# Moving the middle bf16 part of q, k and v from the Pool engine to the Activation engine, with a new split of the low-part work and a new chunk timetable for the feed-forward layer

A Trainium2 kernel in raw Bass, reviewed for correctness before it was run.

## The reference

~~~python
import numpy as np
import jax
import jax.numpy as jnp
def _softmax(x, axis=-1):
    return jax.nn.softmax(x, axis=axis)
def _gelu(x):
    return jax.nn.gelu(x, approximate=True)
def _silu(x):
    return jax.nn.silu(x)
def _sigmoid(x):
    return jax.nn.sigmoid(x)
def _layernorm(x, axis=-1, eps=1e-05):
    m = jnp.mean(x, axis=axis, keepdims=True)
    v = jnp.var(x, axis=axis, keepdims=True)
    return (x - m) / jnp.sqrt(v + eps)
def _scatter_add(tgt, idx, src, axis=0):
    return tgt.at[idx].add(src)
def _segment_sum(src, seg, n):
    return jax.ops.segment_sum(src, seg, n)
kernel_name = 'mk_cond_seq_d2_seqx_r4_830f2a'
def setup_inputs(seed: int=0):
    np.random.seed(seed)
    _w = jnp.asarray
    def _rec_inputs():
        import jax
        import jax.numpy as jnp
        _rk = jax.random.key(seed)
        x = 7.22e-05 + 1 * jax.random.normal(jax.random.fold_in(_rk, 1), (8, 512, 256), jnp.float32)
        _lenS = 512 - jax.random.randint(jax.random.fold_in(_rk, 7), (8,), 0, max(1, 512 // 4) + 1, jnp.int32)
        _lenS2 = 512 - jax.random.randint(jax.random.fold_in(_rk, 8), (8,), 0, max(1, 512 // 4) + 1, jnp.int32)
        cond_256 = -0.0209273 + 1.04763 * jax.random.normal(jax.random.fold_in(_rk, 11), (8, 64), jnp.float32)
        return (x, cond_256)
    x, cond_256 = _rec_inputs()
    def _L0_cond_setup():
        import jax, jax.numpy as jnp
        import numpy as np
        from math import sqrt
        D_MODEL = 256
        N_HEADS = 16
        D_T = 64
        D_HID = 4 * D_MODEL
        EPS = 1e-06
        def _rmsnorm(x):
            return x * jax.lax.rsqrt(jnp.mean(x * x, axis=-1, keepdims=True) + EPS)
        def _ada_rmsnorm(x, t, gamma_w, beta_w):
            gamma = (t @ gamma_w.T)[:, None, :]
            beta = (t @ beta_w.T)[:, None, :]
            return gamma * _rmsnorm(x) + beta
        def _attention(x, W_q, W_k, W_v, W_o):
            b, l, dm = x.shape
            d_head = dm // N_HEADS
            scale = sqrt(N_HEADS / dm)
            def split(y):
                return y.reshape(b, l, N_HEADS, d_head).transpose(0, 2, 1, 3)
            q = split(x @ W_q.T)
            k = split(x @ W_k.T)
            v = split(x @ W_v.T)
            attn = jax.nn.softmax(scale * jnp.einsum('bnqd,bnkd->bnqk', q, k), axis=-1)
            o = jnp.einsum('bnqk,bnkd->bnqd', attn, v)
            o = o.transpose(0, 2, 1, 3).reshape(b, l, dm)
            return o @ W_o.T
        def _swiglu(x, gate_w, hidden_w, out_w, out_b):
            return jax.nn.silu(x @ gate_w.T) * (x @ hidden_w.T) @ out_w.T + out_b
        key = jax.random.key(seed)
        ks = jax.random.split(key, 16)
        s = 0.02
        inp = {'x': jax.random.normal(ks[0], (4, 512, D_MODEL), dtype=jnp.float32), 't': jax.random.normal(ks[1], (4, D_T), dtype=jnp.float32), 'attn_gamma_w': jax.random.normal(ks[2], (D_MODEL, D_T), dtype=jnp.float32) * s, 'attn_beta_w': jax.random.normal(ks[3], (D_MODEL, D_T), dtype=jnp.float32) * s, 'W_q': jax.random.normal(ks[4], (D_MODEL, D_MODEL), dtype=jnp.float32) * s, 'W_k': jax.random.normal(ks[5], (D_MODEL, D_MODEL), dtype=jnp.float32) * s, 'W_v': jax.random.normal(ks[6], (D_MODEL, D_MODEL), dtype=jnp.float32) * s, 'W_o': jax.random.normal(ks[7], (D_MODEL, D_MODEL), dtype=jnp.float32) * s, 'attn_alpha_w': jax.random.normal(ks[8], (D_MODEL, D_T), dtype=jnp.float32) * s, 'ffn_gamma_w': jax.random.normal(ks[9], (D_MODEL, D_T), dtype=jnp.float32) * s, 'ffn_beta_w': jax.random.normal(ks[10], (D_MODEL, D_T), dtype=jnp.float32) * s, 'gate_w': jax.random.normal(ks[11], (D_HID, D_MODEL), dtype=jnp.float32) * s, 'hidden_w': jax.random.normal(ks[12], (D_HID, D_MODEL), dtype=jnp.float32) * s, 'out_w': jax.random.normal(ks[13], (D_MODEL, D_HID), dtype=jnp.float32) * s, 'out_b': jnp.zeros((D_MODEL,), dtype=jnp.float32), 'ffn_alpha_w': jax.random.normal(ks[14], (D_MODEL, D_T), dtype=jnp.float32) * s}
        return inp
    _L0_cond_all = _L0_cond_setup()
    _L0_cond_in = {k: v for k, v in _L0_cond_all.items() if k in ('attn_gamma_w', 'attn_beta_w', 'W_q', 'W_k', 'W_v', 'W_o', 'attn_alpha_w', 'ffn_gamma_w', 'ffn_beta_w', 'gate_w', 'hidden_w', 'out_w', 'out_b', 'ffn_alpha_w')}
    del _L0_cond_all
    def _L1_cond_setup():
        import jax, jax.numpy as jnp
        import numpy as np
        EPS = 1e-06
        def act_quant(x):
            scale = 127.0 / jnp.clip(jnp.max(jnp.abs(x), axis=-1, keepdims=True), 1e-05, None)
            return jnp.clip(jnp.round(x * scale), -128.0, 127.0) / scale
        def weight_quant(w):
            scale = 1.0 / jnp.clip(jnp.mean(jnp.abs(w)), 1e-05, None)
            return jnp.clip(jnp.round(w * scale), -1.0, 1.0) / scale
        key = jax.random.key(seed)
        k0, k1, k2, k3, k4 = jax.random.split(key, 5)
        B, S, D, FF, C = (4, 1024, 256, 1024, 64)
        return {'x': jax.random.normal(k0, (B, S, D), jnp.float32), 'cond': jax.random.normal(k1, (B, C), jnp.float32), 'norm_w': jax.random.normal(k2, (D, C), jnp.float32) * 0.02, 'up_w': jax.random.normal(k3, (2 * FF, D), jnp.float32) * 0.02, 'down_w': jax.random.normal(k4, (D, FF), jnp.float32) * 0.02}
    _L1_cond_all = _L1_cond_setup()
    _L1_cond_in = {k: v for k, v in _L1_cond_all.items() if k in ('norm_w', 'up_w', 'down_w')}
    del _L1_cond_all
    return {'x': x, 'cond_256': cond_256, 'L0_cond_attn_gamma_w': _L0_cond_in['attn_gamma_w'], 'L0_cond_attn_beta_w': _L0_cond_in['attn_beta_w'], 'L0_cond_W_q': _L0_cond_in['W_q'], 'L0_cond_W_k': _L0_cond_in['W_k'], 'L0_cond_W_v': _L0_cond_in['W_v'], 'L0_cond_W_o': _L0_cond_in['W_o'], 'L0_cond_attn_alpha_w': _L0_cond_in['attn_alpha_w'], 'L0_cond_ffn_gamma_w': _L0_cond_in['ffn_gamma_w'], 'L0_cond_ffn_beta_w': _L0_cond_in['ffn_beta_w'], 'L0_cond_gate_w': _L0_cond_in['gate_w'], 'L0_cond_hidden_w': _L0_cond_in['hidden_w'], 'L0_cond_out_w': _L0_cond_in['out_w'], 'L0_cond_out_b': _L0_cond_in['out_b'], 'L0_cond_ffn_alpha_w': _L0_cond_in['ffn_alpha_w'], 'L1_cond_norm_w': _L1_cond_in['norm_w'], 'L1_cond_up_w': _L1_cond_in['up_w'], 'L1_cond_down_w': _L1_cond_in['down_w']}
def reference(x, cond_256, L0_cond_attn_gamma_w, L0_cond_attn_beta_w, L0_cond_W_q, L0_cond_W_k, L0_cond_W_v, L0_cond_W_o, L0_cond_attn_alpha_w, L0_cond_ffn_gamma_w, L0_cond_ffn_beta_w, L0_cond_gate_w, L0_cond_hidden_w, L0_cond_out_w, L0_cond_out_b, L0_cond_ffn_alpha_w, L1_cond_norm_w, L1_cond_up_w, L1_cond_down_w):
    import jax
    import jax.numpy as jnp
    def _L0_cond_ref(x, t, attn_gamma_w, attn_beta_w, W_q, W_k, W_v, W_o, attn_alpha_w, ffn_gamma_w, ffn_beta_w, gate_w, hidden_w, out_w, out_b, ffn_alpha_w):
        import jax, jax.numpy as jnp
        import numpy as np
        from math import sqrt
        D_MODEL = 256
        N_HEADS = 16
        D_T = 64
        D_HID = 4 * D_MODEL
        EPS = 1e-06
        def _rmsnorm(x):
            return x * jax.lax.rsqrt(jnp.mean(x * x, axis=-1, keepdims=True) + EPS)
        def _ada_rmsnorm(x, t, gamma_w, beta_w):
            gamma = (t @ gamma_w.T)[:, None, :]
            beta = (t @ beta_w.T)[:, None, :]
            return gamma * _rmsnorm(x) + beta
        def _attention(x, W_q, W_k, W_v, W_o):
            b, l, dm = x.shape
            d_head = dm // N_HEADS
            scale = sqrt(N_HEADS / dm)
            def split(y):
                return y.reshape(b, l, N_HEADS, d_head).transpose(0, 2, 1, 3)
            q = split(x @ W_q.T)
            k = split(x @ W_k.T)
            v = split(x @ W_v.T)
            attn = jax.nn.softmax(scale * jnp.einsum('bnqd,bnkd->bnqk', q, k), axis=-1)
            o = jnp.einsum('bnqk,bnkd->bnqd', attn, v)
            o = o.transpose(0, 2, 1, 3).reshape(b, l, dm)
            return o @ W_o.T
        def _swiglu(x, gate_w, hidden_w, out_w, out_b):
            return jax.nn.silu(x @ gate_w.T) * (x @ hidden_w.T) @ out_w.T + out_b
        a_alpha = (t @ attn_alpha_w.T)[:, None, :]
        x = x + a_alpha * _attention(_ada_rmsnorm(x, t, attn_gamma_w, attn_beta_w), W_q, W_k, W_v, W_o)
        f_alpha = (t @ ffn_alpha_w.T)[:, None, :]
        return x + f_alpha * _swiglu(_ada_rmsnorm(x, t, ffn_gamma_w, ffn_beta_w), gate_w, hidden_w, out_w, out_b)
    def _L1_cond_ref(x, cond, norm_w, up_w, down_w):
        import jax, jax.numpy as jnp
        import numpy as np
        EPS = 1e-06
        def act_quant(x):
            scale = 127.0 / jnp.clip(jnp.max(jnp.abs(x), axis=-1, keepdims=True), 1e-05, None)
            return jnp.clip(jnp.round(x * scale), -128.0, 127.0) / scale
        def weight_quant(w):
            scale = 1.0 / jnp.clip(jnp.mean(jnp.abs(w)), 1e-05, None)
            return jnp.clip(jnp.round(w * scale), -1.0, 1.0) / scale
        scale = cond @ norm_w.T + 1.0
        ms = jnp.mean(x * x, axis=-1, keepdims=True)
        h = x * (scale[:, None, :] * jax.lax.rsqrt(ms + EPS))
        u = h @ up_w.T
        val, gate = jnp.split(u, 2, axis=-1)
        h = val * jax.nn.gelu(gate, approximate=False)
        hq = h + jax.lax.stop_gradient(act_quant(h) - h)
        wq = down_w + jax.lax.stop_gradient(weight_quant(down_w) - down_w)
        y = hq @ wq.T
        return y + x
    x = _L0_cond_ref(x, cond_256, L0_cond_attn_gamma_w, L0_cond_attn_beta_w, L0_cond_W_q, L0_cond_W_k, L0_cond_W_v, L0_cond_W_o, L0_cond_attn_alpha_w, L0_cond_ffn_gamma_w, L0_cond_ffn_beta_w, L0_cond_gate_w, L0_cond_hidden_w, L0_cond_out_w, L0_cond_out_b, L0_cond_ffn_alpha_w)
    x = _L1_cond_ref(x, cond_256, L1_cond_norm_w, L1_cond_up_w, L1_cond_down_w)
    return x
_drawn_inputs = setup_inputs
def setup_inputs(seed=0):
    import zlib
    import numpy as np
    out = dict(_drawn_inputs(seed))
    spreads = {'L0_cond_out_b': (0.0, 0.1)}
    factors = {}
    for name, (base, spread) in spreads.items():
        noise = np.random.default_rng([zlib.crc32(name.encode()), seed]).standard_normal(out[name].shape)
        drawn = base * np.exp(spread * noise) if base else spread * noise
        out[name] = jnp.asarray(drawn.astype(out[name].dtype))
    for name, factor in factors.items():
        out[name] = (out[name] * factor).astype(out[name].dtype)
    return out
~~~

## The kernel before

This version passed the check below.

Parts that the change does not touch are left out, as marked.

~~~python
from contextlib import ExitStack
import concourse.bass as bass
from concourse import mybir
F32 = mybir.dt.float32
F32R = mybir.dt.float32r
F16 = mybir.dt.float16
BF16 = mybir.dt.bfloat16
ALU = mybir.AluOpType
ACT = mybir.ActivationFunctionType
AX_X = mybir.AxisListType.X
P = 128
EPS = 1e-6
QUANT_EPS = 1e-5
ROUND = 12582912.0
P_SHIFT = 6.931471805599453
def build(nc, x, cond, w, out):
    B, S, D = x.shape
    C = cond.shape[1]
    F = w["gate_w"].shape[0]
    H = 16
    DH = D // H
    SCALE = (H / D) ** 0.5
    KD = D // P
    KF = F // P
    TT = S // P
    HT = P // DH
    NPART = 3
    KROWS = 6 * DH
    VW = NPART * DH + 1
    Q_PARTS = (0, 1, 2, 0, 1, 0)
    K_PARTS = (0, 0, 0, 1, 1, 2)
    NCH = 2 * KF
    HALF = S // 2
    STEPS = 2 * H
    T_SQ1, T_XN1, T_XT1, T_H1, T_HH1, T_HL1 = 1, 2, 3, 4, 5, 6
    T_QK, T_V = (7, 8, 10, 11), (12, 13)
    T_MAX = 18
    GROUP = 4
    T_TURN = [T_MAX + 2 * GROUP * (g + 1) for g in range(H // GROUP)]
    T_ST = T_MAX + 11
    T_PV = T_ST + 3
    T_OT = T_PV + STEPS + 1
    T_OP = (T_OT + 3, T_OT + 4)
    T_SQ2, T_XN2, T_XT2, T_H2, T_HH2, T_HL2 = [T_OT + n for n in (5, 7, 8, 9, 10, 11)]
    T_GH = [T_OT + 13 + n * 15 // 16 for n in range(NCH)]
    T_DOWN = [t + 2 for t in T_GH]
    T_BIAS = T_OT + 17
    assert T_DOWN[-1] + 1 < 3 * STEPS
    NP_BUF = 4
    ON_DVE = [6, 8, 10, 12, 14, 24]
    N_DVE = len(ON_DVE)
    N_POOL = STEPS - N_DVE
    KINDS = ("attn_gamma_w", "attn_beta_w", "ffn_gamma_w", "ffn_beta_w", "norm_w", "attn_alpha_w", "ffn_alpha_w")
    NSC = 5
    with ExitStack() as ctx:
        def sb(name, shape, dt=F32):
            return ctx.enter_context(nc.sbuf_tensor(name, shape, dt))
        def ps(name, shape, dt=F32):
            return ctx.enter_context(nc.psum_tensor(name, shape, dt))
        def sem(name):
            return ctx.enter_context(nc.semaphore(name))
        parts_d = nc.dram_tensor("parts_d", (B, 2, NPART, D, S), BF16).ap()
        v_d = nc.dram_tensor("v_d", (B, P, TT, H, VW), BF16).ap()
        shift_d = nc.dram_tensor("shift_d", (B, NPART, H * TT, P), BF16).ap()
        alpha_d = nc.dram_tensor("alpha_d", (B, 3 * D), F32).ap()
        x2_d = nc.dram_tensor("x2_d", (B, S, D), F32).ap()
        wqkv = [sb(f"wqkv{i}", [P, KD, 3 * D], F32R) for i in range(2)]
        wo = [sb(f"wo{i}", [P, KD, D], F32R) for i in range(2)]
        wgh = [sb(f"wgh{i}", [P, KD, 2 * F], F32R) for i in range(2)]
        wout = [sb(f"wout{i}", [P, KF, D], F32R) for i in range(2)]
        wup = wgh
        ident = sb("ident", [P, P], F32)
        ident_bf = sb("ident_bf", [P, P], BF16)
        ones = sb("ones", [P, P], F32)
        half_pow = sb("half_pow", [P, TT], F32)
        condr = sb("condr", [B, C])
        condT = sb("condT", [C, B])
        p32 = sb("p32", [P, NP_BUF, 2 * S])
        p32_flat = p32[:, :, :].rearrange("p n t -> p (n t)")
        n_cw = len(KINDS) * KD * C
        cw = p32_flat[:, 0:n_cw].rearrange("p (n k c) -> p n k c", n=len(KINDS), k=KD)
        cwT = p32_flat[0:C, n_cw:n_cw + len(KINDS) * D].rearrange("c (n d) -> c n d", n=len(KINDS))
        table = sb("table", [P, NSC * KD, B])
# ... lines 84 to 98 left out
        hs = [sb(f"hs{i}", [P, KD, S], F32R) for i in range(2)]
        qk3 = sb("qk3", [P, 2, NPART, S], BF16)
        v3 = sb("v3", [P, TT, H, VW], BF16)
        qst = sb("qst", [P, H, S], BF16)
        kst = sb("kst", [P, H, S], BF16)
# ... lines 104 to 145 left out
        XT_BANK, QK_BANK, V_BANK, OT_BANK, OP_BANK = (2, 0), (0, 1, 1, 2), (0, 2), (0, 1), (1, 2)
        Y_BANK = 2
# ... lines 148 to 162 left out
        def need(eng, name, per, b, k):
# ... lines 164 to 166 left out
            eng.wait_ge(s[name], v)
        def past(eng, b):
            if not isinstance(b, int):
                eng.sem_inc(s["past"], 1)
# ... lines 171 to 192 left out
        L_Q, L_QT, L_DOWN = 0, 1, 2
        def tiles_at(i, prev, here, nxt):
            def at(z, lag):
                n = (z - lag) // TT
# ... lines 197 to 205 left out
        WG = (groups(cols(raw_qkvo), 3 * KD, KD, wqkv)
# ... lines 207 to 209 left out
        WG_UP = groups(cols(raw_up), 2 * KF, KD, wup)
# ... lines 211 to 214 left out
        def _(sp):
            def need_sp(name, per, b, k):
                need(sp, name, per, b, k)
                past(sp, b)
# ... lines 219 to 230 left out
            def stack(b, tile):
# ... lines 232 to 234 left out
                for st, which, parts in ((qst, 0, Q_PARTS), (kst, 1, K_PARTS)):
                    for g, part in enumerate(parts):
                        sp.dma_start(st[g * DH:(g + 1) * DH, tile * HT:(tile + 1) * HT, :],
                                     parts_d[bass.ds(b, 1), which, part, tile * P:(tile + 1) * P, :].rearrange("o (h d) t -> d (o h) t", d=DH)).then_inc(s[f"stack{tile}_ld"], 16)
            def v_load(b, tile):
                need_sp("v_st", 16, b, 16)
                need_sp("pv_mm", STEPS, b - 1, HT * 2 * (tile + 1))
                h0 = tile * HT
                sp.dma_start(vst[:, :, h0:h0 + HT, :],
                             v_d[bass.ds(b, 1), :, :, h0:h0 + HT, :].rearrange("o p t h w -> p (o t) (h w)")).then_inc(s[f"v{tile}_ld"], 16)
            def shift(b, g):
                n0, n1 = g * GROUP * TT, (g + 1) * GROUP * TT
                need_sp("shift_c", 5 * (H // GROUP), b, 5 * (g + 1))
                sp.dma_start(shift_d[bass.ds(b, 1), :, n0:n1, :].rearrange("o n m t -> m (o n) t"), shift3[:, :, :]).then_inc(s["shift_st"], 16)
                need_sp("shift_st", 16 * (H // GROUP), b, 16 * (g + 1))
                need_sp("st_mm", 2 * STEPS, b - 1, 4 * GROUP * (g + 1))
                sp.dma_start(qst[KROWS:KROWS + NPART, g * GROUP:(g + 1) * GROUP, :],
                             shift_d[bass.ds(b, 1), :, n0:n1, :].rearrange("o n (h j) t -> (o n) h (j t)", h=GROUP)).then_inc(s["shift_ld"], 16)
            def store_parts(b, j):
                need_sp("qk_l", 2 * KD, b, j + 1)
                sp.dma_start(parts_d[bass.ds(b, 1), j % 2, :, (j // 2) * P:(j // 2 + 1) * P, :].rearrange("o n p t -> p (o n) t"),
                             qk3[:, j % 2, :, :]).then_inc(s[f"parts{j % 2}_st"], 16)
            def store_x2(b):
                need_sp("x2_", 2, b, 2)
                sp.dma_start(rows_of(x2_d, b), x1[:, :, :]).then_inc(s["x2_st"], 16)
            def iteration(i, prev, here, prep):
                last, nxt = i - 1, i + 1
                if not here and prev:
                    sp.wait_ge(s["st_mm"], 2 * STEPS * B)
                    sp.dma_start(raw_down.rearrange("p (r i) -> p r i", i=F), w["down_w"].rearrange("(r p) i -> p r i", p=P)).then_inc(s["raw_down_load"], 16)
                    sp.dma_start(raw_up, w["up_w"].rearrange("(r p) i -> p r i", p=P)).then_inc(s["raw_up_load"], 16)
                if prep:
                    need_sp("sq1", TT, nxt, 0)
                    need_sp("xn1", TT, nxt, 0)
                    sp.dma_start(xa[:, :, :], rows_of(x, nxt)).then_inc(s["xa_load"], 16)
                if not isinstance(i, int) or i >= 2:
                    store_x2(i - 2)
                if prev:
                    need_sp("x1_", 2, last, 0)
                    sp.dma_start(xr[:, :, :], rows_of(x, last)).then_inc(s["xr_load"], 16)
                    need_sp("yt", 2, last, 0)
                    need_sp("x1b", 1, last, 0)
                    sp.dma_start(al[:, :], alpha_d[bass.ds(last, 1), :].broadcast_to([P, 3 * D])).then_inc(s["al_load"], 16)
                if here:
                    v_load(i, 1)
                    shift(i, 1)
                if prep:
                    store_parts(nxt, 0)
                    store_parts(nxt, 1)
                if here:
                    shift(i, 2)
                if prep:
                    store_parts(nxt, 2)
                    store_parts(nxt, 3)
                    if isinstance(i, int) and i == -1:
                        sp.wait_ge(s["wt_hi"], len(WG))
                        sp.wait_ge(s["wt_lo"], len(WG))
                    stack(nxt, 0)
                    need_sp("v_l", TT, nxt, TT)
                    sp.dma_start(v_d[bass.ds(nxt, 1), :, :, :, :].rearrange("o p t h w -> p (o t h w)"), v3[:, :, :, :]).then_inc(s["v_st"], 16)
                    v_load(nxt, 0)
                if here:
                    shift(i, 3)
                if prep:
                    shift(nxt, 0)
                    stack(nxt, 1)
                if prev and not here:
                    store_x2(last)
            run_pipeline(sp, iteration)
            sp.wait_ge(s["x2_st"], 16 * B)
            def tile_of(t, b, n):
                return t[bass.ds(b, 1), n * P:(n + 1) * P, :].rearrange("o p d -> p (o d)")
            def iteration_b(i, *there):
                at = tiles_at(i, *there)
                for z in range(TT):
                    for b, t in at(z, L_SQ3):
                        need_sp("xn3", TT, b, t + 1 - TT)
                        sp.dma_start(xa[:, t, :], tile_of(x2_d, b, t)).then_inc(s[f"x2_ld{t}"], 16)
                    for b, t in at(z, L_DOWN):
                        need_sp("final", TT, b, t + 1)
                        sp.dma_start(tile_of(out, b, t), x1[:, t, :]).then_inc(s[f"out_st{t}"], 16)
                    for b, t in at(z, 0):
                        need_sp("final", TT, b, t + 1 - TT)
                        sp.dma_start(xr[:, t, :], tile_of(x2_d, b, t)).then_inc(s[f"xr_ld{t}"], 16)
            run_pipeline(sp, iteration_b)
            for t in range(TT):
                sp.wait_ge(s[f"out_st{t}"], 16 * B)
        @block.gpsimd
        def _(pool):
            pool.memset(ident[:, :], 0.0).then_inc(s["ident_set"], 1)
            pool.memset(ident_bf[:, :], 0.0).then_inc(s["ident_set"], 1)
            pool.wait_ge(s["ident_set"], 2)
            for m in (ident, ident_bf):
                pool.affine_select(out=m[:, :], in_=m[:, :], compare_op=ALU.not_equal, fill=1.0, base=0,
                                   pattern=[[-1, P]], channel_multiplier=1).then_inc(s["ident_set"], 1)
            pool.memset(ones[:, :], 1.0).then_inc(s["consts_set"], 1)
            pool.memset(half_pow[:, :], -0.5).then_inc(s["consts_set"], 1)
            pool.memset(v3[:, :, :, VW - 1:VW], 1.0).then_inc(s["consts_set"], 1)
            pool.wait_ge(s["consts_set"], 3)
            pool.wait_ge(s["wt_lo"], len(WG))
            pool.memset(kst[KROWS:KROWS + NPART, :, :], 1.0).then_inc(s["kones"], 1)
            pool.wait_ge(s["kones"], 1)
            def rstd(b, i):
                need(pool, f"sq{i}", TT, b, TT)
                past(pool, b)
                st = stat[:, i % 2]
                pool.tensor_scalar(st[:, 1, :], st[:, 0, :], 1.0 / D, EPS, ALU.mult, ALU.add).then_inc(s[f"ms{i}"], 1)
                need(pool, f"ms{i}", 1, b, 1)
                pool.tensor_tensor(st[:, 2, :], st[:, 1, :], half_pow[:, :], ALU.pow).then_inc(s[f"rs{i}"], 1)
            def h_lo(b, i, h):
                for k in range(KD):
                    need(pool, f"hh{i}", KD, b, k + 1)
                    pool.tensor_tensor(h[1][:, k, :], h32[:, k, :], h[0][:, k, :].bitcast(F32), ALU.subtract).then_inc(s[f"hl{i}"], 1)
            def low(b, m):
                need(pool, "ph_", STEPS, b, m + 1)
                need(pool, "pv_mm", STEPS, b, m + 1 - NP_BUF)
                pool.tensor_tensor(pl[:, m % NP_BUF, :], p32[:, m % NP_BUF, :], ph[:, m % NP_BUF, :], ALU.subtract).then_inc(s["pl_pool"], 1)
            def qk_parts(b, j):
                need(pool, "qk_r", 2 * KD, b, j + 1)
                past(pool, b)
                pool.tensor_scalar(qk3[:, j % 2, 1, :], rest[j], 1.0, 0.0, ALU.mult, ALU.add).then_inc(s["qk_m"], 1)
                need(pool, "qk_m", 2 * KD, b, j + 1)
                pool.tensor_tensor(qk3[:, j % 2, 2, :], rest[j], qk3[:, j % 2, 1, :], ALU.subtract).then_inc(s["qk_l"], 1)
            def v_parts(b, j):
                for t in (2 * j, 2 * j + 1):
                    need(pool, "v_r", TT // 2, b, j + 1)
                    past(pool, b)
                    res = rest[2 + j].rearrange("p (t h d) -> p t h d", t=2, h=H)[:, t % 2]
                    pool.tensor_scalar(v3[:, t, :, DH:2 * DH], res, 1.0, 0.0, ALU.mult, ALU.add).then_inc(s["v_m"], 1)
                    need(pool, "v_m", TT, b, t + 1)
                    pool.tensor_tensor(v3[:, t, :, 2 * DH:3 * DH], res, v3[:, t, :, DH:2 * DH], ALU.subtract).then_inc(s["v_l"], 1)
            def bias(b):
                need(pool, "xn2", TT, b, TT)
                need(pool, "al_load", 16, b, 16)
                pool.tensor_tensor(x1[:, :, :], x1[:, :, :], al[:, 2 * D:3 * D].unsqueeze(1).broadcast_to([P, TT, D]), ALU.add).then_inc(s["x1b"], 1)
            def a_low(b, n):
                need(pool, "ah", NCH, b, n + 1)
                need(pool, "y_mm", NCH, b, n - 1)
                pool.tensor_tensor(a2[1][:, n % 2, :], a32[:, n % 2, :], a2[0][:, n % 2, :].bitcast(F32), ALU.subtract).then_inc(s["a_lo"], 1)
            def iteration(i, *there):
                at, stream = timeline(i, *there)
                for z in range(STEPS):
                    for b in at(z, T_SQ1):
                        rstd(b, 1)
                    for b in at(z, T_SQ2 + 1):
                        rstd(b, 2)
                    for n, t in enumerate(T_GH):
                        for b in at(z, t + 2):
                            a_low(b, n)
                    for b in at(z, T_HL1):
                        h_lo(b, 1, hp)
                    for b in at(z, T_HL2):
                        h_lo(b, 2, hs)
                    for j, t in enumerate(T_QK):
                        for b in at(z, t + 2):
                            qk_parts(b, j)
                    for j, t in enumerate(T_V):
                        for b in at(z, t + 2):
                            v_parts(b, j)
                    for b, m in stream(z, T_ST + 1):
                        if m not in ON_DVE:
                            low(b, m)
                    for b in at(z, T_BIAS):
                        bias(b)
            run_pipeline(pool, iteration)
            def rstd_b(b, t):
                need(pool, "sq3", TT, b, t + 1)
                past(pool, b)
                pool.tensor_scalar(stat[:, 0, 1, t:t + 1], stat[:, 0, 0, t:t + 1], 1.0 / D, EPS, ALU.mult, ALU.add).then_inc(s["ms3"], 1)
                need(pool, "ms3", TT, b, t + 1)
                pool.tensor_tensor(stat[:, 0, 2, t:t + 1], stat[:, 0, 1, t:t + 1], half_pow[:, 0:1], ALU.pow).then_inc(s["rs3"], 1)
            def h_lo_b(b, t):
                need(pool, "hh3", TT, b, t + 1)
                a = slice(t * P, (t + 1) * P)
                pool.tensor_tensor(hs[1][:, :, a], h32[:, :, a], hs[0][:, :, a].bitcast(F32), ALU.subtract).then_inc(s["hl3"], 1)
            def integers(b, t):
                need(pool, "q32_", TT, b, t + 1)
                need(pool, "q_t", TT, b, t - 1)
                past(pool, b)
                pool.tensor_scalar(qi[t % 2], q32[t % 2], -ROUND, 1.0, ALU.add, ALU.mult).then_inc(s["qi_"], 1)
            def iteration_b(i, *there):
                at = tiles_at(i, *there)
# ... lines 417 to 425 left out
        def _(act):
            def split_hi(gs, t_sem, hi_sem, lo_sem):
                for g, (_, dst) in enumerate(gs):
                    act.wait_ge(s[t_sem], g + 1)
                    act.copy(dst[0], wbank[g % 4][:, :]).then_inc(s[hi_sem], 1)
            split_hi(WG, "wt_t", "wt_hi", "wt_lo")
            def squares(b, i, src):
                for t in range(TT):
                    act.activation(xn[:, t, :], src[:, t, :], ACT.Square, accum_out=stat[:, i % 2, 0, t:t + 1]).then_inc(s[f"sq{i}"], 1)
            def h_hi(b, i, h):
                for k in range(KD):
                    need(act, f"h32_{i}", KD, b, k + 1)
                    act.copy(h[0][:, k, :], h32[:, k, :]).then_inc(s[f"hh{i}"], 1)
            def exp(b, m):
                for k in range(2):
                    need(act, "st_mm", 2 * STEPS, b, 2 * m + k + 1)
                    if k == 0:
                        need_low(act, b, m - NP_BUF)
                    act.activation(p32[:, m % NP_BUF, k * S:(k + 1) * S], stb[k], ACT.Exp, scale=SCALE).then_inc(s["exp_"], 1)
            def high(b, m):
                need(act, "exp_", 2 * STEPS, b, 2 * m + 2)
                need(act, "pv_mm", STEPS, b, m + 1 - NP_BUF)
                act.copy(ph[:, m % NP_BUF, :], p32[:, m % NP_BUF, :]).then_inc(s["ph_"], 1)
            def tanh(b, n):
                need(act, "gh_mm", NCH, b, n + 1)
                if n == 0:
                    need(act, "qk_l", 2 * KD, b + 2, 2)
                need(act, "u_", NCH, b, n - 1)
                act.activation(th[:, n % 2, :], gen[n % 2][:, 0:HALF], ACT.Tanh, scale=0.5).then_inc(s["tanh_"], 1)
            def a_high(b, n):
                need(act, "a_", NCH, b, n + 1)
                need(act, "y_mm", NCH, b, n - 1)
                act.copy(a2[0][:, n % 2, :], a32[:, n % 2, :]).then_inc(s["ah"], 1)
            def qk_high(b, j):
                need(act, "qk_mm", 2 * KD, b, j + 1)
                need(act, f"parts{j % 2}_st", 16 * KD, b, 16 * (j // 2))
                act.copy(qk3[:, j % 2, 0, :], gen[QK_BANK[j]][:, :]).then_inc(s["qk_h"], 1)
            def v_high(b, j):
                need(act, "v_mm", TT // 2, b, j + 1)
                need(act, "v_st", 16, b, 0)
                act.copy(v3[:, 2 * j:2 * j + 2, :, 0:DH], gen[V_BANK[j]][:, :].rearrange("p (t h d) -> p t h d", t=2, h=H)).then_inc(s["v_h"], 1)
            def o_high(b):
                need(act, "gh_mm", NCH, b, 0)
                for k in range(KD):
                    need(act, "o_t", KD, b, k + 1)
                    act.copy(hs[0][:, k, :], gen[OT_BANK[k]][:, :]).then_inc(s["oh"], 1)
            def iteration(i, *there):
                at, stream = timeline(i, *there)
                for z in range(STEPS):
                    for j, t in enumerate(T_QK):
                        for b in at(z, t + 1):
                            qk_high(b, j)
                    for j, t in enumerate(T_V):
                        for b in at(z, t + 1):
                            v_high(b, j)
                    for b in at(z, T_OT + 1):
                        o_high(b)
                    for n, t in enumerate(T_GH):
                        for b in at(z, t + 1):
                            tanh(b, n)
                        for b in at(z, t + 2):
                            a_high(b, n)
                    for b, m in stream(z, T_ST):
                        exp(b, m)
                    for b in at(z, T_SQ1):
                        need(act, "xa_load", 16, b, 16)
                        need(act, "v_l", TT, b, 0)
                        need(act, "xt2", KD, b - 3, KD)
                        squares(b, 1, xa)
                    for b in at(z, T_HH1):
                        need(act, "v_mm", TT // 2, b, 0)
                        h_hi(b, 1, hp)
                    for b in at(z, T_SQ2):
                        need(act, "x1_", 2, b, 2)
                        need(act, "xt1", KD, b + 2, KD)
                        squares(b, 2, x1)
                    for b in at(z, T_HH2):
                        h_hi(b, 2, hs)
                    for b, m in stream(z, T_ST + 1):
                        high(b, m)
            run_pipeline(act, iteration)
            split_hi(WG_UP, "up_t", "up_hi", "up_lo")
            def iteration_b(i, *there):
                at = tiles_at(i, *there)
                for z in range(TT):
                    for b, t in at(z, L_HH3):
                        need(act, "h32_3", KD * TT, b, KD * (t + 1))
                        need(act, "v2_mm", 2 * TT, b, 2 * (t + 1 - TT))
                        a = slice(t * P, (t + 1) * P)
                        act.copy(hs[0][:, :, a], h32[:, :, a]).then_inc(s["hh3"], 1)
                    for b, t in at(z, L_SQ3):
                        need(act, f"x2_ld{t}", 16, b, 16)
                        need(act, "xt3", TT, b, t + 1 - TT)
                        act.activation(xn[:, t, :], xa[:, t, :], ACT.Square, accum_out=stat[:, 0, 0, t:t + 1]).then_inc(s["sq3"], 1)
                    for b, t in at(z, 0):
                        for c in range(2):
                            need(act, "g_mm", 2 * TT, b, 2 * t + c + 1)
                            need(act, "hmul", 2 * TT, b, 2 * t + c - 1)
                            act.activation(ge[:, c, 0:S], smb[c], ACT.Gelu).then_inc(s["gelu"], 1)
            run_pipeline(act, iteration_b)
        @block.vector
        def _(dve):
# ... lines 528 to 534 left out
            dve.tensor_copy(table[:, 0:nt - KD, :].rearrange("p n b -> p (n b)"), gen[1][:, 0:(nt - KD) * B]).then_inc(s["tab_copy"], 1)
            dve.tensor_scalar(table[:, nt - KD:nt, :].rearrange("p n b -> p (n b)"), gen[1][:, (nt - KD) * B:nt * B], 1.0, None, ALU.add).then_inc(s["tab_copy"], 1)
            dve.wait_ge(s["row_mm"], 1)
            dve.tensor_copy(arow[:, 0:2 * D], pvb[0:B, :]).then_inc(s["row_copy"], 1)
            dve.wait_ge(s["row_copy"], 1)
            dve.wait_ge(s["ob_load"], 16)
            dve.tensor_tensor(arow[:, 2 * D:3 * D], arow[:, D:2 * D], obrow[:, :], ALU.mult).then_inc(s["row_ob"], 1)
            def split_lo(gs, hi_sem, lo_sem):
                for g, (_, dst) in enumerate(gs):
                    dve.wait_ge(s[hi_sem], g + 1)
                    dve.tensor_tensor(dst[1], wbank[g % 4][:, :], dst[0].bitcast(F32), ALU.subtract).then_inc(s[lo_sem], 1)
            split_lo(WG, "wt_hi", "wt_lo")
            dve.wait_ge(s["tab_copy"], 2)
            def xnorm(b, i, src):
                need(dve, f"rs{i}", 1, b, 1)
                for t in range(TT):
                    dve.tensor_scalar(xn[:, t, :], src[:, t, :], stat[:, i % 2, 2, t:t + 1], None, ALU.mult).then_inc(s[f"xn{i}"], 1)
            def affine(b, i, gamma, beta, c):
                for k in range(KD):
                    need(dve, f"xt{i}", KD, b, k + 1)
                    scale = cur[:, c, gamma * KD + k:gamma * KD + k + 1]
                    if beta is None:
                        dve.tensor_scalar(h32[:, k, :], gen[XT_BANK[k]][:, :], scale, None, ALU.mult).then_inc(s[f"h32_{i}"], 1)
                    else:
                        dve.tensor_scalar(h32[:, k, :], gen[XT_BANK[k]][:, :], scale, cur[:, c, beta * KD + k:beta * KD + k + 1],
                                          ALU.mult, ALU.add).then_inc(s[f"h32_{i}"], 1)
            def tiles(t):
                return t.rearrange("p (t d) -> p t d", t=2)
            def scaled(name, to, src, col):
                dve.tensor_tensor(tiles(to), tiles(src[:, :]),
                                  al[:, col:col + D].unsqueeze(1).broadcast_to([P, 2, D]), ALU.mult).then_inc(s[name], 1)
            def maxima(b, n):
                need(dve, "smax_mm", 2 * STEPS, b, n + 1)
                dve.tensor_reduce(negmax[:, n // TT, n % TT:n % TT + 1], smb[n % 2], AX_X, ALU.max, negate=True).then_inc(s["smax"], 1)
            def shift_parts(b, g):
                ng = H // GROUP
                need(dve, "shift_t", ng, b, g + 1)
                dve.tensor_scalar(shift32[:, 0, :], smb[0][0:GROUP * TT, 0:P], P_SHIFT / SCALE, None, ALU.add).then_inc(s["shift_c"], 1)
                need(dve, "shift_st", 16 * ng, b, 16 * g)
                need(dve, "shift_c", 5 * ng, b, 5 * g + 1)
                dve.tensor_copy(shift3[:, 0, :], shift32[:, 0, :]).then_inc(s["shift_c"], 1)
                need(dve, "shift_c", 5 * ng, b, 5 * g + 2)
                dve.tensor_tensor(shift32[:, 1, :], shift32[:, 0, :], shift3[:, 0, :], ALU.subtract).then_inc(s["shift_c"], 1)
                need(dve, "shift_c", 5 * ng, b, 5 * g + 3)
                dve.tensor_copy(shift3[:, 1, :], shift32[:, 1, :]).then_inc(s["shift_c"], 1)
                need(dve, "shift_c", 5 * ng, b, 5 * g + 4)
                dve.tensor_tensor(shift3[:, 2, :], shift32[:, 1, :], shift3[:, 1, :], ALU.subtract).then_inc(s["shift_c"], 1)
            def low(b, m):
                need(dve, "ph_", STEPS, b, m + 1)
                need(dve, "pv_mm", STEPS, b, m + 1 - NP_BUF)
                dve.tensor_tensor(pl[:, m % NP_BUF, :], p32[:, m % NP_BUF, :], ph[:, m % NP_BUF, :], ALU.subtract).then_inc(s["pl_dve"], 1)
            def heads_out(b, r):
                need(dve, "pv_mm", STEPS, b, 4 * r + 4)
                need(dve, "o_norm", H, b, 2 * r)
                pv = pvb[:, 0:2 * TT * VW].rearrange("p (q w) -> p q w", w=VW)
                dve.tensor_reduce(osum[:, :, :], pv[:, :, 0:NPART * DH].rearrange("p q (n d) -> p q d n", n=NPART),
                                  AX_X, ALU.add).then_inc(s["o_sum"], 1)
                dve.reciprocal(orec[:, :].unsqueeze(2), pv[:, :, VW - 1:VW]).then_inc(s["o_rec"], 1)
                need(dve, "o_sum", H // 2, b, r + 1)
# ... lines 594 to 596 left out
                for k in range(2):
                    h = 2 * r + k
                    dve.tensor_tensor(o[:, :, h * DH:(h + 1) * DH], osum[:, k * TT:(k + 1) * TT, :],
                                      orec[:, k * TT:(k + 1) * TT].unsqueeze(2).broadcast_to([P, TT, DH]), ALU.mult).then_inc(s["o_norm"], 1)
            def qk_rest(b, j):
                need(dve, "qk_h", 2 * KD, b, j + 1)
                dve.tensor_tensor(rest[j], gen[QK_BANK[j]][:, :], qk3[:, j % 2, 0, :], ALU.subtract).then_inc(s["qk_r"], 1)
            def v_rest(b, j):
                need(dve, "v_h", TT // 2, b, j + 1)
                need(dve, "qk_l", 2 * KD, b, 3 + j)
                dve.tensor_tensor(rest[2 + j].rearrange("p (t h d) -> p t h d", t=2, h=H),
                                  gen[V_BANK[j]][:, :].rearrange("p (t h d) -> p t h d", t=2, h=H),
                                  v3[:, 2 * j:2 * j + 2, :, 0:DH], ALU.subtract).then_inc(s["v_r"], 1)
            def o_low(b):
                for k in range(KD):
                    need(dve, "oh", KD, b, k + 1)
                    dve.tensor_tensor(hs[1][:, k, :], gen[OT_BANK[k]][:, :], hs[0][:, k, :].bitcast(F32), ALU.subtract).then_inc(s["ol"], 1)
            def first_residual(b, c):
                if c == 0:
# ... lines 616 to 621 left out
                need(dve, "xt_", 2, b, c + 1)
                dve.tensor_tensor(x1[:, 2 * c:2 * c + 2, :], tiles(xt[c]), xr[:, 2 * c:2 * c + 2, :], ALU.add).then_inc(s["x1_"], 1)
            def swiglu(b, n):
                need(dve, "tanh_", NCH, b, n + 1)
                dve.scalar_tensor_tensor(out=ug[:, n % 2, :], in0=th[:, n % 2, :], scalar=1.0,
                                         in1=gen[n % 2][:, 0:HALF], op0=ALU.add, op1=ALU.mult).then_inc(s["u_"], 1)
                need(dve, "u_", NCH, b, n + 1)
                need(dve, "a_lo", NCH, b, n - 1)
                dve.scalar_tensor_tensor(out=a32[:, n % 2, :], in0=ug[:, n % 2, :], scalar=0.5,
                                         in1=gen[n % 2][:, HALF:2 * HALF], op0=ALU.mult, op1=ALU.mult).then_inc(s["a_"], 1)
            def second_residual(b, c):
                if c == 0:
# ... lines 634 to 636 left out
                need(dve, "yt", 2, b, c + 1)
                dve.tensor_tensor(x1[:, 2 * c:2 * c + 2, :], tiles(h32[:, c, :]), x1[:, 2 * c:2 * c + 2, :], ALU.add).then_inc(s["x2_"], 1)
            def iteration(i, *there):
                at, stream = timeline(i, *there)
# ... lines 641 to 684 left out
            dve.wait_ge(s["raw_down_load"], 16)
            dve.tensor_reduce(wabs[:, :], raw_down, AX_X, ALU.add, apply_absolute_value=True).then_inc(s["wsum"], 1)
            dve.wait_ge(s["wsum_mm"], 1)
            dve.tensor_scalar(wmean[:, :], gen[0][:, 0:1], 1.0 / (D * F), QUANT_EPS, ALU.mult, ALU.max).then_inc(s["wq_"], 1)
            dve.wait_ge(s["wq_"], 1)
            dve.reciprocal(winv[:, :], wmean[:, :]).then_inc(s["wq_"], 1)
            dve.wait_ge(s["wq_"], 2)
            dve.tensor_scalar(tern_t, raw_down, winv[:, 0:1], 1.0, ALU.mult, ALU.min).then_inc(s["wq_"], 1)
            dve.wait_ge(s["wq_"], 3)
            dve.tensor_scalar(raw_down, tern_t, -1.0, ROUND, ALU.max, ALU.add).then_inc(s["wq_"], 1)
            dve.wait_ge(s["wq_"], 4)
            dve.tensor_scalar(tern, raw_down, ROUND, None, ALU.subtract).then_inc(s["tern"], 1)
            dve.wait_ge(s["tern_t_"], 1)
            dve.tensor_copy(wdown[:, :, :].rearrange("p k n -> p (k n)"), core_flat[:, 0:KD * P * KF // 2].bitcast(BF16)).then_inc(s["tern_c"], 1)
            split_lo(WG_UP, "up_hi", "up_lo")
            def norm_b(b, t):
# ... lines 701 to 703 left out
                need(dve, "rs3", TT, b, t + 1)
                dve.tensor_scalar(xn[:, t, :], xa[:, t, :], stat[:, 0, 2, t:t + 1], None, ALU.mult).then_inc(s["xn3"], 1)
            def scale_b(b, t):
                need(dve, "xt3", TT, b, t + 1)
                if t == 0:
                    need(dve, "cur_set", 1, b, B + 1)
                for k in range(KD):
                    dve.tensor_scalar(h32[:, k, t * P:(t + 1) * P], xt_bank[:, k * P:(k + 1) * P], cur[:, 0, 4 * KD + k:4 * KD + k + 1],
                                      None, ALU.mult).then_inc(s["h32_3"], 1)
            def h_mul(b, t, c):
                need(dve, "gelu", 2 * TT, b, 2 * t + c + 1)
                need(dve, "v2_mm", 2 * TT, b, 2 * t + c + 1)
                dve.tensor_tensor(hb[t % 2][:, c * S:(c + 1) * S], stb[c], ge[:, c, 0:S], ALU.mult).then_inc(s["hmul"], 1)
            def quantise(b, t):
                need(dve, "hmul", 2 * TT, b, 2 * t + 2)
                q = [qs[:, t, n:n + 1] for n in range(4)]
                dve.tensor_reduce(q[0], hb[t % 2], AX_X, ALU.max, apply_absolute_value=True).then_inc(s["amax"], 1)
                need(dve, "amax", TT, b, t + 1)
                dve.tensor_scalar(q[1], q[0], QUANT_EPS, 1.0 / 127.0, ALU.max, ALU.mult).then_inc(s["qscale"], 1)
                need(dve, "qscale", 3 * TT, b, 3 * t + 1)
                dve.reciprocal(q[2], q[1]).then_inc(s["qscale"], 1)
                dve.tensor_scalar(q[3], q[1], wmean[:, 0:1], None, ALU.mult).then_inc(s["qscale"], 1)
                need(dve, "qscale", 3 * TT, b, 3 * t + 3)
                need(dve, "qi_", TT, b, t - 1)
                dve.tensor_scalar(q32[t % 2], hb[t % 2], q[2], ROUND, ALU.mult, ALU.add).then_inc(s["q32_"], 1)
            def q_copy(b, t):
                need(dve, "q_t", TT, b, t + 1)
                need(dve, "d_mm", TT, b, t - 1)
                dve.tensor_scalar(qT[t % 2], qt_bank, 127.0, -128.0, ALU.min, ALU.max).then_inc(s["q_tc"], 1)
            def finish(b, t):
# ... lines 734 to 736 left out
                dve.scalar_tensor_tensor(out=x1[:, t, :], in0=down_bank, scalar=qs[:, t, 3:4],
                                         in1=xr[:, t, :], op0=ALU.mult, op1=ALU.add).then_inc(s["final"], 1)
            def iteration_b(i, *there):
                at = tiles_at(i, *there)
# ... lines 741 to 991 left out
_INS = ["x", "cond_256"] + ["L0_cond_" + n for n in _L0] + ["L1_cond_" + n for n in _L1]
def kernel(**inputs):
# ... lines 994 to 998 left out
    for name in _INS:
        a = _np.ascontiguousarray(inputs[name])
        arrays[f"in_{name}_dram"] = a
        aps[name] = nc.dram_tensor(f"in_{name}_dram", a.shape, mybir.dt.from_np(a.dtype), kind="ExternalInput").ap()
    out = nc.dram_tensor("out_dram", arrays["in_x_dram"].shape, F32, kind="ExternalOutput").ap()
# ... lines 1004 to 1008 left out
~~~

## The change

The change relieves the Pool engine in the main pipeline. The middle bf16 part of q, k and v becomes a copy on the Activation engine (`qk_middle`, `v_middle`). Pool keeps only the final subtraction, which for v now covers two token tiles in one instruction, so `v_m` and `v_l` count `TT // 2` per batch. The softmax low parts given to the Vector engine grow from six to seven and, but for m=12, sit at other steps. The step that carries two feed-forward chunks moves from chunks 0 and 1 to chunks 5 and 6, while the last chunk keeps its time.

~~~diff
--- before.py
+++ after.py
@@ -41,14 +41,14 @@
     T_PV = T_ST + 3
     T_OT = T_PV + STEPS + 1
     T_OP = (T_OT + 3, T_OT + 4)
     T_SQ2, T_XN2, T_XT2, T_H2, T_HH2, T_HL2 = [T_OT + n for n in (5, 7, 8, 9, 10, 11)]
-    T_GH = [T_OT + 13 + n * 15 // 16 for n in range(NCH)]
+    T_GH = [T_OT + 13 + n - (n > 5) for n in range(NCH)]
     T_DOWN = [t + 2 for t in T_GH]
     T_BIAS = T_OT + 17
     assert T_DOWN[-1] + 1 < 3 * STEPS
     NP_BUF = 4
-    ON_DVE = [6, 8, 10, 12, 14, 24]
+    ON_DVE = [4, 7, 9, 12, 15, 17, 26]
     N_DVE = len(ON_DVE)
     N_POOL = STEPS - N_DVE
     KINDS = ("attn_gamma_w", "attn_beta_w", "ffn_gamma_w", "ffn_beta_w", "norm_w", "attn_alpha_w", "ffn_alpha_w")
     NSC = 5
@@ -289,9 +289,9 @@
                     if isinstance(i, int) and i == -1:
                         sp.wait_ge(s["wt_hi"], len(WG))
                         sp.wait_ge(s["wt_lo"], len(WG))
                     stack(nxt, 0)
-                    need_sp("v_l", TT, nxt, TT)
+                    need_sp("v_l", TT // 2, nxt, TT // 2)
                     sp.dma_start(v_d[bass.ds(nxt, 1), :, :, :, :].rearrange("o p t h w -> p (o t h w)"), v3[:, :, :, :]).then_inc(s["v_st"], 16)
                     v_load(nxt, 0)
                 if here:
                     shift(i, 3)
@@ -349,21 +349,14 @@
                 need(pool, "ph_", STEPS, b, m + 1)
                 need(pool, "pv_mm", STEPS, b, m + 1 - NP_BUF)
                 pool.tensor_tensor(pl[:, m % NP_BUF, :], p32[:, m % NP_BUF, :], ph[:, m % NP_BUF, :], ALU.subtract).then_inc(s["pl_pool"], 1)
             def qk_parts(b, j):
-                need(pool, "qk_r", 2 * KD, b, j + 1)
-                past(pool, b)
-                pool.tensor_scalar(qk3[:, j % 2, 1, :], rest[j], 1.0, 0.0, ALU.mult, ALU.add).then_inc(s["qk_m"], 1)
                 need(pool, "qk_m", 2 * KD, b, j + 1)
                 pool.tensor_tensor(qk3[:, j % 2, 2, :], rest[j], qk3[:, j % 2, 1, :], ALU.subtract).then_inc(s["qk_l"], 1)
             def v_parts(b, j):
-                for t in (2 * j, 2 * j + 1):
-                    need(pool, "v_r", TT // 2, b, j + 1)
-                    past(pool, b)
-                    res = rest[2 + j].rearrange("p (t h d) -> p t h d", t=2, h=H)[:, t % 2]
-                    pool.tensor_scalar(v3[:, t, :, DH:2 * DH], res, 1.0, 0.0, ALU.mult, ALU.add).then_inc(s["v_m"], 1)
-                    need(pool, "v_m", TT, b, t + 1)
-                    pool.tensor_tensor(v3[:, t, :, 2 * DH:3 * DH], res, v3[:, t, :, DH:2 * DH], ALU.subtract).then_inc(s["v_l"], 1)
+                need(pool, "v_m", TT // 2, b, j + 1)
+                res = rest[2 + j].rearrange("p (t h d) -> p t h d", t=2, h=H)
+                pool.tensor_tensor(v3[:, 2 * j:2 * j + 2, :, 2 * DH:3 * DH], res, v3[:, 2 * j:2 * j + 2, :, DH:2 * DH], ALU.subtract).then_inc(s["v_l"], 1)
             def bias(b):
                 need(pool, "xn2", TT, b, TT)
                 need(pool, "al_load", 16, b, 16)
                 pool.tensor_tensor(x1[:, :, :], x1[:, :, :], al[:, 2 * D:3 * D].unsqueeze(1).broadcast_to([P, TT, D]), ALU.add).then_inc(s["x1b"], 1)
@@ -463,8 +456,14 @@
             def v_high(b, j):
                 need(act, "v_mm", TT // 2, b, j + 1)
                 need(act, "v_st", 16, b, 0)
                 act.copy(v3[:, 2 * j:2 * j + 2, :, 0:DH], gen[V_BANK[j]][:, :].rearrange("p (t h d) -> p t h d", t=2, h=H)).then_inc(s["v_h"], 1)
+            def qk_middle(b, j):
+                need(act, "qk_r", 2 * KD, b, j + 1)
+                act.copy(qk3[:, j % 2, 1, :], rest[j]).then_inc(s["qk_m"], 1)
+            def v_middle(b, j):
+                need(act, "v_r", TT // 2, b, j + 1)
+                act.copy(v3[:, 2 * j:2 * j + 2, :, DH:2 * DH], rest[2 + j].rearrange("p (t h d) -> p t h d", t=2, h=H)).then_inc(s["v_m"], 1)
             def o_high(b):
                 need(act, "gh_mm", NCH, b, 0)
                 for k in range(KD):
                     need(act, "o_t", KD, b, k + 1)
@@ -472,11 +471,15 @@
             def iteration(i, *there):
                 at, stream = timeline(i, *there)
                 for z in range(STEPS):
                     for j, t in enumerate(T_QK):
+                        for b in at(z, t + 2):
+                            qk_middle(b, j)
                         for b in at(z, t + 1):
                             qk_high(b, j)
                     for j, t in enumerate(T_V):
+                        for b in at(z, t + 2):
+                            v_middle(b, j)
                         for b in at(z, t + 1):
                             v_high(b, j)
                     for b in at(z, T_OT + 1):
                         o_high(b)
@@ -488,9 +491,9 @@
                     for b, m in stream(z, T_ST):
                         exp(b, m)
                     for b in at(z, T_SQ1):
                         need(act, "xa_load", 16, b, 16)
-                        need(act, "v_l", TT, b, 0)
+                        need(act, "v_l", TT // 2, b, 0)
                         need(act, "xt2", KD, b - 3, KD)
                         squares(b, 1, xa)
                     for b in at(z, T_HH1):
                         need(act, "v_mm", TT // 2, b, 0)
~~~

## The check

The check is the build for the chip, then a run in the instruction-level simulator with its race detector on. The run must end, and the outputs must be finite and agree with the reference within bounds. The ways it can end:

A. it passes
B. a data race: two accesses to the same memory (SBUF, PSUM or DRAM) that nothing orders, a PSUM bank conflict among them
C. a semaphore race: a wait that different increments can meet, or an increment or clear that is not ordered with a wait and can change what the wait sees
D. deadlock or hang: instructions wait on each other for ever, whether the build finds the cycle, the simulator stops, or the run times out
E. NaN or inf turns up in an output or on the way
F. wrong values: finite, but they differ from the reference by more than the check allows
G. a read of memory that was never written or still holds another tile's data, or an access out of bounds
H. the build refuses the kernel: no space, an operand or instruction that the hardware rules do not allow, or a check of the builder such as low-precision accumulation
I. the chip stops the program with an error

## The review, before the run

Constants: TT=4, KD=2, NCH=16, STEPS=32, T_ST=29, T_PV=32, T_OT=65.

**Counts.** `v_parts` runs for j=0,1 and increments `v_l` once each, so 2 per batch. Both visible waits use `TT // 2`: SP waits for 2·nxt+2, and `squares` waits for 2·b. `v_m` gets 2 per batch from `v_middle`, and Pool waits with `TT // 2`. `qk_m` gets 4 per batch, matching `2 * KD`. Each of these semaphores has a single incrementing engine. A wait on `v_l` with the old factor in omitted code would hang. PE reads v through `vst`, so it has no evident need for one.

**`rest`.** DVE writes it, `qk_r` or `v_r` releases ACT, and `qk_m` or `v_m` releases Pool. Pool no longer waits on `qk_r` itself, but ACT did before incrementing. `qk_l` and `v_l` therefore still mark the last read. Among the later writers that keep their guards are `tanh` at n==0, `v_rest` with `3 + j`, and `squares`.

**`qk3`.** `qk_middle(b, 2)` overwrites part 1 of slot 0 and waits only on `qk_r`. `qk_high(b, 2)` came earlier on ACT and waited on `parts0_st`. That store waited on `qk_l`, which follows Pool's read. Slot 1 and the next batch work the same way.

**`v3`.** `v_high` waits for the previous `v_st` before `v_middle` in ACT order, and Pool's write follows `v_m`. The ones column is untouched.

**ACT order.** At z=9 ACT runs `qk_middle(0)`, then `qk_high(1)`; the pattern continues to `v_middle(1)` at z=15. Each middle waits on DVE work from what should be the step before. `qk_high(b, 2)` at z=11 needs the store of part 0, hence Pool at z=9, hence ACT at z=9. That has no cycle.

**`ON_DVE`.** Low m runs at z=(m+30) mod 32, so the Vector lows sit at z=2,5,7,10,13,15,24. `exp(m+4)` comes three steps later at m+33, and `pv` two steps later at m+32. z=2 coincides with `T_TURN[1]`, where DVE also does `shift_parts`. A low placed before it could block a maxima matmul and then `exp`. The old m=12 at z=10 coincided with `T_TURN[2]` in the same way and passed. N_DVE=7 and N_POOL=25 follow from the list.

**`T_GH`.** Offsets from T_OT+13 are now 0,1,2,3,4,5,5,6,…,14, so only chunks 1 to 5 move, one step later. Chunk 6 reuses `gen[0]` one step after chunk 4, and chunk 7 reuses `gen[1]` one step after chunk 5. Before, chunk 2 followed chunk 0 at the same distance.
- `tanh(6)` needs `u_` of chunk 4.
- `swiglu(6)` needs `a_lo(4)`, which Pool makes at offset 6 from `ah(4)`, first in that ACT step.
- `a_high(6)` needs the down matmul of chunk 4, one step earlier.
- Each chain points backwards. The last down is at 94, so the assertion sees 95 < 96.

**Operands.** `v_middle` uses the output shape of `v_high`. Pool's wider subtract reads and writes SBUF only, and t and h merge because H·VW=784 is 16 strides of 49. DVE already runs a `tensor_tensor` of this shape. The removed `past` calls stood before `tensor_scalar`; Pool's other `tensor_tensor` calls follow `need` directly.

**Numerics.** A copy of fp32 to bf16 replaces x·1+0 with the same destination dtype, and that stored value is still subtracted from the remainder. The low-part subtraction is the same on either engine. No PSUM access is added by the middle copies.

**Least trust.** The order inside each step on DVE and PE is not shown. The new low at z=2 and the doubled chunks at z=19 and z=20 depend on it, though both patterns have a passing precedent.

Chances: A 82%, B 4%, C 2%, D 7%, E 0.5%, F 2%, G 0.5%, H 1.5%, I 0.5%.

Forecast: A

## The result

The version passed the check.

## Which parts matter

Each of these was run through the same check:

- the change without its part at lines 45 to 45 (from `T_GH = [T_OT + 13 + n * 15 // 16 for n in range(NCH)]`) of the kernel before: passed the check
- the change without its part at lines 353 to 355 (from `need(pool, "qk_r", 2 * KD, b, j + 1)`) of the kernel before: failed with a data race ("RaceCondition: Single-core race (core 0) / WRITE(qk3) without proper synchronization with prior op WRITE(qk3) which is Activation instruction #24, but this WRITE is only synchronized with Activation instructions through #23. / Prior Instruction I-1803 : ACT TensorCopy wait:S[qk_r]>=1 out=[dt.bfloat16@qk3_set+512:[[3072, 128], [1, 512]]] in=[dt.float32@th_set:[[512, 128], [1, 512]]]  update:S[qk_m]++1")

## Why

The result is case A. The change holds because each middle part keeps exactly one writer, and the counts of `v_m` and `v_l` were changed at both ends in the printed code.

**One writer for part 1 of `qk3`.** DVE writes `rest[j]` and increments `qk_r`. ACT waits with `need(act, "qk_r", 2 * KD, b, j + 1)`, copies into part 1 and increments `qk_m`. Pool waits with `need(pool, "qk_m", 2 * KD, b, j + 1)` and subtracts. Pool needs no wait of its own on `qk_r`, since ACT's increment follows ACT's wait.

The run that kept lines 353 to 355 decides this place. There Pool still wrote part 1 after waiting only on `qk_r`. Nothing in that wait covers ACT's copy of the same bytes, and the check stopped with WRITE(qk3) against "prior op WRITE(qk3) which is Activation instruction #24".

The printed prior instruction fits `qk_middle`. It waits on `qk_r`, increments `qk_m` and starts at offset 512 in rows of 3072. A row is 2 · 3 · 512 elements, so offset 512 is part 1 of slot 0. In that run `qk_m` would also have had two incrementing engines, but the reported fault is the data race.

**Reuse of `qk3`.** Part 1 of slot 0 is written again for j=2. ACT first runs `qk_high(b, 2)`, which waits on `parts0_st`. SP starts that store only after `need_sp("qk_l", 2 * KD, b, j + 1)`, and `qk_l` comes from Pool's read of part 1. Dropping the `parts…_st` wait would, as far as the printed code shows, leave the rewrite unordered with the store's read (not run).

**Reuse of `rest`.** Pool's subtract is still the last read, so `qk_l` and `v_l` still mark the end of use. The guards `need(act, "qk_l", 2 * KD, b + 2, 2)` in `tanh` and `need(dve, "qk_l", 2 * KD, b, 3 + j)` in `v_rest` keep their meaning.

**`v_m` and `v_l`.** `v_parts` runs for j=0 and 1 and now increments `v_l` once per call, 2 per batch. The waits in SP and before `squares` both use `TT // 2`.

SP's wait, if left at `TT`, would have asked for 4 after two increments in batch 0. That wait stands in SP's code before the `v_st` store. ACT's `v_high` of the next batch, which leads to further `v_l` increments, waits for that store. SP and ACT would then wait on each other (not run).

**Timetable.** With T_OT=65, only chunks 1 to 5 move, each one step later. Chunks 6 to 15 keep their steps, and the last down step stays at 94. The change without its `T_GH` part also passed, so the other parts pass with either timetable.

**Numerics.** The remainder is taken against the stored bf16 value, `qk3[:, j % 2, 1, :]`. A difference in how the middle part is rounded would therefore go into the low part.

**Not settled.** No run isolates the `v_parts` merge, the `TT // 2` waits or `ON_DVE`. Much of the DVE loop and the helper bodies are left out, so the order inside a step there rests on the passing runs alone. No run printed above gives a time, so whether the change is faster is open.

## On a chip

No chip run is shown, and speed in particular is open. The Trainium skill's page "SBUF — State Buffer" says a Vector instruction with two SBUF inputs and a Pool instruction that reads SBUF take turns on a shared port. The effect of moving softmax subtractions from Pool to the Vector engine through `ON_DVE` would therefore have to be measured.

## The review in hindsight

The forecast was right. The deciding step was the paragraph on `rest`: "Pool no longer waits on `qk_r` itself, but ACT did before incrementing." With the count of "a single incrementing engine" for each semaphore, it closed the handover from ACT to Pool. The run that kept Pool's lines kept its wait on `qk_r` too, so it does not test this handover; it shows that Pool's write had to go.

The review did not spell out the other half: deleting Pool's `tensor_scalar` is what leaves a single writer of part 1. It treated the deletion as a lost wait on `qk_r`, lost `past` calls and, under Numerics, a copy that replaces x·1+0; it did not say that a write left on Pool would race with ACT's.

Its least trust went partly to the doubled chunks at z=19 and z=20. Leaving out the `T_GH` part passed too, so that place does not decide the outcome. The other half of that worry, the new Vector low at z=2, is present in both passing runs, and no run takes it out.

## What to carry to other kernels

When a step moves from one engine to another, check that the old write is deleted as well as the new one added. If both remain behind the same input semaphore, that semaphore does not order the two writes, which is the race the run above reported.

Before a consumer drops its wait on the original producer, check that the semaphore it still waits on is incremented, for the same item, by an instruction that comes after a wait on that producer, and check what else the dropped wait ordered. When the number of increments per batch changes, recount every wait on that semaphore with its factor.
